# A change to a kernel

A Trainium2 kernel in Tile for eight cores. Each change is traced through the code before it is run; then its result is given, and at the end why.

## The inputs

From the reference program:

~~~python
kernel_name = 'mk_metaformer_d1_conv_nchw96_cbf418'
~~~

The reference program's inputs, by name, type and shape, before any split over the cores:

~~~text
x: bfloat16 [4, 96, 256, 256]
L0_conv_Wv: bfloat16 [96, 96]
L0_conv_bv: bfloat16 [96]
L0_conv_Wqk: bfloat16 [192, 96]
L0_conv_bqk: bfloat16 [192]
L0_conv_Wm1: bfloat16 [2, 256]
L0_conv_bm1: bfloat16 [256]
L0_conv_Wm2: bfloat16 [256, 3]
L0_conv_bm2: bfloat16 [3]
L0_conv_Wdw: bfloat16 [96, 1, 5, 5]
L0_conv_bdw: bfloat16 [96]
L0_conv_Wp: bfloat16 [96, 96]
L0_conv_bp: bfloat16 [96]
L0_ffn_W1: bfloat16 [384, 96]
L0_ffn_b1: bfloat16 [384]
L0_ffn_W2: bfloat16 [96, 384]
L0_ffn_b2: bfloat16 [96]
~~~

## The kernel

This version passes the check below. Parts that the changes do not touch are left out, as marked.

~~~python
import numpy as np
import concourse.bass as bass
from concourse import mybir
from concourse.replica_groups import get_cc_xor_peer_info
BF = mybir.dt.bfloat16
F16 = mybir.dt.float16
F32 = mybir.dt.float32
I16 = mybir.dt.int16
ALU = mybir.AluOpType
ACT = mybir.ActivationFunctionType
AX = mybir.AxisListType
C = 96
HID = 384
NB = 16
T = 2048
SCALE = 32.0 ** -0.5
CHUNKS = [(s,) for s in range(16)]
EARLY = {"x", "sqa", "rb", "vc", "q", "k", "vt", "P", "am", "av", "ar", "at", "rf", "rbf", "Rb"}
MAGIC = 1.5 * 2.0 ** 31
def input_shard_spec():
    return {"x": (("core_a", "core_b"), None, None, None)}
def _consts():
# ... lines 23 to 25 left out
    rel = np.stack([np.repeat(v, 15), np.tile(v, 15)]).astype(np.float32)
# ... lines 27 to 38 left out
def kernel(tc, ins, outs):
# ... lines 40 to 53 left out
    with es:
        cp = es.enter_context(tc.tile_pool(name="consts", bufs=1))
        pp = es.enter_context(tc.tile_pool(name="psum", bufs=1, space=bass.MemoryType.PSUM))
        dp = es.enter_context(tc.tile_pool(name="dram", bufs=1, space=bass.MemoryType.DRAM))
        def W(shape, dt, tag, bufs=1):
            return (wpb if tag in EARLY else pools["late"]).tile(shape, dt, name=tag, tag=tag, bufs=bufs)
        def PS(tag="mm", bufs=3, shape=(128, 512), dt=F32):
            return pp.tile(list(shape), dt, name=tag, tag=tag, bufs=bufs)
        ident = cp.tile([128, 128], BF, name="ident")
        idf16 = cp.tile([128, 128], F16, name="idf16")
        sel = cp.tile([128, 16, 32], BF, name="sel")
        flag = cp.tile([128, 1], F32, name="flag")
        nflag = cp.tile([128, 1], F32, name="nflag")
        ones = cp.tile([128, 1], BF, name="ones")
        pools = {}
        wpb = es.enter_context(tc.tile_pool(name="early", bufs=1))
        def load_rows(dst, i0, n):
            xi = x[0]
            if i0 + n <= 126:
                nc.sync.dma_start(dst, xi[:, bass.ds(hh * 128 + (2 + i0), n), :])
            elif i0 >= 126:
                nc.sync.dma_start(dst, xi[:, bass.ds(hh * (-128) + (128 + i0 - 126), n), :])
            else:
                k = 126 - i0
                load_rows(dst[:, 0:k], i0, k)
                load_rows(dst[:, k:n], 126, n - k)
# ... lines 80 to 83 left out
        stage_pool = tc.tile_pool(name="stage", bufs=1)
        sp = stage_pool.__enter__()
        idst = sp.tile([128, 128], F32, name="idst")
# ... lines 87 to 93 left out
        for nm, key, bkey, r0 in (("q", "L0_conv_Wqk", "L0_conv_bqk", 0), ("k", "L0_conv_Wqk", "L0_conv_bqk", 96), ("v", "L0_conv_Wv", "L0_conv_bv", 0)):
            raw = sp.tile([C, C], BF, name="raw" + nm)
            nc.sync.dma_start(raw[:], ins[key][r0:r0 + C, :])
            s = sp.tile([C, 1], F32, name="rs" + nm)
            nc.vector.tensor_reduce(s[:], raw[:], AX.X, ALU.add)
            nc.vector.tensor_scalar(s[:], s[:], -1.0 / C, None, op0=ALU.mult)
            cen = sp.tile([C, C], F16, name="cen" + nm)
# ... lines 101 to 103 left out
            w = cp.tile([128, C], F16, name="wT" + nm)
            nc.vector.memset(w[C:128, :], 0.0)
            nc.vector.tensor_copy(w[:C, :], ps[:])
            br = sp.tile([C + 1, C], BF, name="br" + nm)
# ... lines 108 to 110 left out
        rawp = sp.tile([C, C], BF, name="rawp")
# ... lines 112 to 114 left out
        wpT = cp.tile([128, C], BF, name="wpT")
        nc.vector.memset(wpT[C:128, :], 0.0)
        nc.vector.tensor_copy(wpT[:C, :], ps[:])
        bdw = sp.tile([C, 1], BF, name="bdw")
        nc.sync.dma_start(bdw[:], ins["L0_conv_bdw"][:].rearrange("(o a) -> o a", a=1))
        bpr = sp.tile([C, 1], BF, name="bpr")
# ... lines 121 to 123 left out
        cvec = cp.tile([C, 1], F32, name="cvec")
        nc.vector.tensor_tensor(cvec[:], ps[:], bpr[:], op=ALU.add)
        def q_mul_tile(dst_f16, src):
            nc.vector.tensor_copy(dst_f16, src)
            nc.vector.tensor_scalar(dst_f16.bitcast(I16), dst_f16.bitcast(I16), MAGIC, MAGIC, op0=ALU.add, op1=ALU.subtract)
        w1T = cp.tile([128, HID], F16, name="w1T")
        nc.vector.memset(w1T[C:128, :], 0.0)
        w2T = cp.tile([128, 3, C], F16, name="w2T")
        for i in range(3):
            r = sp.tile([128, C], BF, name="w1r%d" % i)
            nc.sync.dma_start(r[:], ins["L0_ffn_W1"][i * 128:(i + 1) * 128, :])
            rq = sp.tile([128, C], F16, name="w1q%d" % i)
# ... lines 136 to 139 left out
        r = sp.tile([C, HID], BF, name="w2r")
        nc.sync.dma_start(r[:], ins["L0_ffn_W2"][:, :])
        rq = sp.tile([C, HID], F16, name="w2q")
# ... lines 143 to 147 left out
        b1 = cp.tile([128, 3], F32, name="b1")
        b2 = cp.tile([C, 1], F32, name="b2")
        b1r = sp.tile([128, 3], BF, name="b1r")
        nc.sync.dma_start(b1r[:], ins["L0_ffn_b1"][:].rearrange("(i p) -> p i", p=128))
        b1h = sp.tile([128, 4], F16, name="b1h")
        nc.vector.tensor_copy(b1h[:, 0:3], b1r[:])
        b2r = sp.tile([C, 1], BF, name="b2r")
# ... lines 155 to 160 left out
        relt = sp.tile([2, 225], F32, name="relt")
        nc.sync.dma_start(relt[:], d_rel[:, :])
        wm1r = sp.tile([2, 256], BF, name="wm1r")
        nc.sync.dma_start(wm1r[:], ins["L0_conv_Wm1"][:, :])
        wm1 = sp.tile([2, 256], F32, name="wm1")
        nc.vector.tensor_copy(wm1[:], wm1r[:])
        bm1r = sp.tile([128, 2], BF, name="bm1r")
        nc.sync.dma_start(bm1r[:], ins["L0_conv_bm1"][:].rearrange("(i p) -> p i", p=128))
        bm1 = sp.tile([128, 2], F32, name="bm1")
        nc.vector.tensor_copy(bm1[:], bm1r[:])
        wm2r = sp.tile([128, 2, 3], BF, name="wm2r")
        nc.sync.dma_start(wm2r[:], ins["L0_conv_Wm2"][:, :].rearrange("(i p) h -> p i h", p=128))
        wm2 = sp.tile([128, 2, 3], F16, name="wm2")
        nc.vector.tensor_copy(wm2[:], wm2r[:])
        bm2r = sp.tile([128, 3], BF, name="bm2r")
        nc.sync.dma_start(bm2r[:], ins["L0_conv_bm2"][:].partition_broadcast(128))
        hid = sp.tile([128, 2, 15, 15], F32, name="hid")
        for i in range(2):
            ps = PS(shape=(128, 225))
            nc.tensor.matmul(ps[:], wm1[:, i * 128:(i + 1) * 128], relt[:], start=True, stop=True)
            nc.scalar.activation(hid[:, i].rearrange("p a b -> p (a b)"), ps[:], ACT.Relu, bias=bm1[:, i:i + 1])
        h8 = sp.tile([128, 2, 2, 8, 15, 8], F16, name="h8")
        for b0 in range(8):
            nc.vector.tensor_copy(h8[:, 0, :, b0], hid[:, :, :, b0:b0 + 8])
            nc.vector.tensor_tensor(h8[:, 1, :, b0], hid[:, :, :, b0:b0 + 8], h8[:, 0, :, b0], op=ALU.subtract)
        mc = sp.tile([128, 64], F32, name="mc")
        mr_ = sp.tile([128, 64], F32, name="mr_")
        nc.sync.dma_start(mc[:], d_samec[:, :])
        nc.sync.dma_start(mr_[:], d_diffr[:, :])
        BT = cp.tile([128, 4, 3, 64], F16, name="BT")
        def bias_table():
            psb = PS(shape=(64, 64, 3))
            for n in range(64):
                ny, nx = n // 8, n % 8
                for i in range(4):
                    nc.tensor.matmul(psb[:, n, :], h8[:, i // 2, i % 2, 7 - nx, 7 - ny:15 - ny, :].rearrange("p a b -> p (a b)"), wm2[:, i % 2, :], start=(i == 0), stop=(i == 3))
            bsum = sp.tile([128, 64, 3], F32, name="bsum")
            nc.vector.tensor_tensor(bsum[:64], psb[:], bm2r[:64].unsqueeze(1).to_broadcast([64, 64, 3]), op=ALU.add)
            psb = PS(shape=(128, 64, 3))
            nc.tensor.matmul(psb[64:128].rearrange("p n h -> p (n h)"), idst[:64, :64], bsum[:64].rearrange("p n h -> p (n h)"), start=True, stop=True)
            nc.vector.tensor_copy(bsum[64:128], psb[64:128])
            bh = sp.tile([128, 3, 64], F32, name="bh")
            bt3 = sp.tile([128, 3, 64], F32, name="bt3")
            rowf = sp.tile([128, 64], F32, name="rowf")
            nc.vector.tensor_scalar(rowf[:], mr_[:], flag[:, 0:1], None, op0=ALU.mult)
            nc.vector.tensor_scalar(rowf[:], rowf[:], -1.0, 1.0, op0=ALU.mult, op1=ALU.add)
            nc.vector.tensor_copy(bh[:], bsum[:].rearrange("p n h -> p h n"))
            b3 = [128, 3, 64]
            both = sp.tile([128, 64], F32, name="both")
            nc.vector.tensor_tensor(both[:], mc[:], rowf[:], op=ALU.mult)
            nc.vector.tensor_scalar(BT[:, 0], bh[:], 1.0 / SCALE, None, op0=ALU.mult)
            nc.vector.tensor_tensor(both[:], both[:], rowf[:], op=ALU.subtract)
            nc.vector.tensor_scalar(both[:], both[:], 100.0 / SCALE, None, op0=ALU.mult)
            nc.vector.tensor_scalar(mc[:], mc[:], 100.0 / SCALE, -100.0 / SCALE, op0=ALU.mult, op1=ALU.add)
            nc.vector.tensor_scalar(rowf[:], rowf[:], 100.0, -100.0, op0=ALU.mult, op1=ALU.add)
            nc.vector.tensor_tensor(bt3[:], bh[:], rowf[:].unsqueeze(1).to_broadcast(b3), op=ALU.add)
            nc.vector.tensor_scalar(BT[:, 2], bt3[:], 1.0 / SCALE, None, op0=ALU.mult)
            nc.vector.tensor_copy(BT[:, 1], mc[:].unsqueeze(1).to_broadcast(b3))
            nc.vector.tensor_copy(BT[:, 3], both[:].unsqueeze(1).to_broadcast(b3))
        sels = sp.tile([128, 16, 32], F32, name="sels")
        nc.sync.dma_start(sels[:].rearrange("p a b -> p (a b)"), d_sel[:, :])
        nc.vector.tensor_copy(sel[:], sels[:])
        wdr = sp.tile([C, 5, 5], BF, name="wdr")
        nc.sync.dma_start(wdr[:].rearrange("c a b -> c (a b)"), ins["L0_conv_Wdw"][:, 0, :, :].rearrange("c a b -> c (a b)"))
        Z = [dp.tile([C, 6, 20, 16, 2], BF, name="Zd%d" % i) for i in range(2)]
        def put_z(i, w):
            wi = sp.tile([C, 6, 20, 16, 2], BF, name="wi%d" % i)
            for pq in range(2):
                nc.vector.tensor_copy(wi[:, :, :, :, pq], w[:, pq:pq + 6])
            nc.sync.dma_start(Z[i][:].rearrange("c d r s q -> c (d r s q)"), wi[:].rearrange("c d r s q -> c (d r s q)"))
        wz = sp.tile([C, 7, 20, 16], BF, name="wz")
# ... lines 232 to 239 left out
        CW = cp.tile([128, 3, 32, 128], BF, name="CWt")
        def load_cw(zt, r0, r1, g0=0, g1=32):
            for c_ in range(3):
                for par in range(2):
                    p0 = c_ * 40 + par
                    for t in range(3):
                        d = 3 - 2 * (t - 1) - par
                        m0 = c_ * 32
                        src = zt[:, d, r0:r1].rearrange("(g c) r s q -> c r g (s q)", c=3)[c_]
                        nc.sync.dma_start(CW[p0 + 2 * r0:p0 + 2 * r1 - 1:2, t, g0:g1, m0:m0 + 32], src[:, g0:g1])
        def late_taps():
            wl = sp.tile([C, 7, 20, 16], BF, name="wl")
            nc.vector.tensor_copy(wl[:].rearrange("c d r s -> c (d r s)"), wz[:].rearrange("c d r s -> c (d r s)"))
            for (r, s) in ((14, 10), (14, 11), (15, 11), (12, 12), (13, 12), (13, 13)):
                nc.vector.tensor_scalar(wl[:, :, r, s], wl[:, :, r, s], nflag[:C, 0:1], None, op0=ALU.mult)
            wfl = sp.tile([C, 5, 5], F32, name="wfl")
            nc.vector.tensor_scalar(wfl[:], wdr[:], flag[:C, 0:1], None, op0=ALU.mult)
            for (r, s, dy) in ((12, 10, 4), (11, 11, 4), (12, 11, 3), (15, 12, 1), (16, 12, 0), (15, 13, 0)):
                for dx in range(5):
                    d = 5 - dx
                    nc.vector.tensor_tensor(wl[:, d, r, s:s + 1], wl[:, d, r, s:s + 1], wfl[:, dy, dx:dx + 1], op=ALU.add)
            put_z(1, wl)
            stage_pool.__exit__(None, None, None)
            pools["late"] = es.enter_context(tc.tile_pool(name="late", bufs=1, reuse_waits="tile"))
        Vd = dp.tile([C, 132, 2, 130], BF, name="Vd")
        CVd = [dp.tile([C, 16, 2, 128], BF, name="CVd%d" % u) for u in range(8)]
        r1d = [dp.tile([16, 128], F16, name="r1d%d" % s) for s in range(17)]
        r2d = [dp.tile([16, 128], F16, name="r2d%d" % s) for s in range(16)]
        Rd = [dp.tile([C, 64], BF, name="Rd%d" % s) for s in range(16)]
        chunk_of = {b: c for c, bs in enumerate(CHUNKS) for b in bs}
        mine = [nc.dram_tensor("mine%d" % c, [C, len(bs) * T], BF) for c, bs in enumerate(CHUNKS)]
        every = [nc.dram_tensor("every%d" % c, [8, C, len(bs) * T], BF) for c, bs in enumerate(CHUNKS)]
        mhalf = cp.tile([128, 16], F32, name="mhalf")
        nc.vector.memset(mhalf[:], -0.5)
        xs_t = [cp.tile([128, T], F16, name="xs%d" % i) for i in range(2)]
        ao_t = [cp.tile([128, 8, 256], BF, name="ao%d" % i) for i in range(5)]
        cv_t = [cp.tile([128, 8, 2, 128], BF, name="cv%d" % i) for i in range(1)]
        xe = cp.tile([128, 1024], F16, name="xe")
        tt_t = [cp.tile([128, T], F16, name="tt%d" % i) for i in range(2)]
        ci_t = cp.tile([128, 32, 130], BF, name="ci")
        for t_ in xs_t + [xe]:
            nc.gpsimd.memset(t_[C:128, :].bitcast(F32), 0.0)
            nc.gpsimd.memset(t_[C:C + 1, :], 1.0)
        def clear_pads():
            nc.gpsimd.memset(CW[:].rearrange("p a b c -> p (a b c)").bitcast(F32), 0.0)
            nc.gpsimd.memset(ci_t[96:128].rearrange("p a b -> p (a b)").bitcast(F32), 0.0)
            for t_ in ao_t:
                nc.gpsimd.memset(t_[C:128].rearrange("p a b -> p (a b)").bitcast(F32), 0.0)
            for t_ in cv_t:
                nc.gpsimd.memset(t_[C:128].rearrange("p a b c -> p (a b c)").bitcast(F32), 0.0)
            for t_ in tt_t:
                nc.gpsimd.memset(t_[C:128, :].bitcast(F32), 0.0)
        cen = cp.tile([C, C], F16, name="cen")
        nc.vector.tensor_scalar(cen[:], idf16[:C, :C], 1.0 / C, None, op0=ALU.subtract)
        def evac(e, o, i):
            if e == "v":
                nc.vector.tensor_copy(o, i)
            else:
                nc.scalar.activation(o, i, ACT.Copy)
        class Stats:
            def __init__(self, xt, sq, nch, eps, dtile, tag):
                self.__dict__.update(xt=xt, sq=sq, nch=nch, eps=eps, dt=dtile, tag=tag)
            def mm(self):
                self.st = st = PS(shape=(128, 2, self.nch))
                for c in range(self.nch):
                    sl = slice(c * 128, (c + 1) * 128)
                    nc.tensor.matmul(st[:, 0, c:c + 1], self.xt[:, sl], ones[:C, :], start=True, stop=True)
                    nc.tensor.matmul(st[:, 1, c:c + 1], self.sq[:, sl], ones[:C, :], start=True, stop=True)
            def small(self):
                nch, tag, st = self.nch, self.tag, self.st
                m = W([128, 16], F32, tag + "m", 2)
                v = W([128, 16], F32, tag + "v", 2)
                self.rr = rr = W([128, 32], F16, tag + "r", 2)
                nc.vector.tensor_scalar(m[:, :nch], st[:, 0, :], 1.0 / C, None, op0=ALU.mult)
                nc.vector.tensor_tensor(v[:, :nch], m[:, :nch], m[:, :nch], op=ALU.mult)
                nc.vector.scalar_tensor_tensor(v[:, :nch], st[:, 1, :], 1.0 / C, v[:, :nch], op0=ALU.mult, op1=ALU.subtract)
                nc.vector.tensor_scalar(v[:, :nch], v[:, :nch], 0.0, self.eps, op0=ALU.max, op1=ALU.add)
                nc.gpsimd.tensor_tensor(rr[:, :nch], v[:, :nch], mhalf[:, :nch], op=ALU.pow)
            def fin(self):
                k = self.nch
                tp = PS(shape=(32, 128), dt=F16)
                nc.tensor.transpose(tp[:k, :], self.rr[:, :k], idf16[:])
                ts = W([32, 128], F16, self.tag + "t", 2)
                nc.vector.tensor_copy(ts[:k, :], tp[:k, :])
                nc.sync.dma_start(self.dt[0:k, :], ts[:k, :])
        def vtile():
            vc = W([C, 2216], BF, "vc", 1)
            def view(o):
                return vc[:, o:o + 2080].rearrange("c (r q i) -> c r q i", q=2, i=130)
            return vc, view
        def v_store(vc, view, n, dst_rows):
            nc.gpsimd.tensor_copy(view(0)[:, :n, :, 1:3], view(129)[:, :n, :, 0:2])
            v = view(0)
            nc.gpsimd.tensor_copy(v[:, :n, 0, 0:1], v[:, :n, 0, 2:3])
            nc.gpsimd.tensor_copy(v[:, :n, 1, 0:1], v[:, :n, 1, 1:2])
            nc.gpsimd.tensor_copy(v[:, :n, 0, 129:130], v[:, :n, 0, 128:129])
            nc.gpsimd.tensor_copy(v[:, :n, 1, 129:130], v[:, :n, 1, 127:128])
            for (i0, k0, m) in dst_rows:
                nc.gpsimd.dma_start(Vd[:, i0:i0 + m].rearrange("c r q i -> c (r q i)"), vc[:, k0 * 260:(k0 + m) * 260])
        class Ln1:
            def __init__(self, loads, nrows, dtile, xs):
                self.n = nrows * 256
                self.dt, self.xs, self.nrows = dtile, xs, nrows
                if loads[0][1] - 2 in (0, 8):
                    self.xt = first_x[(loads[0][1] - 2) // 8]
                    return
                self.xt = W([C, T], BF, "x", 3)
                xv = self.xt[:, :self.n].rearrange("c (r w) -> c r w", w=256)
                for (k, i0, m) in loads:
                    load_rows(xv[:, k:k + m], i0, m)
            def square(self):
                sq = W([C, T], BF, "sqa", 1)
                nc.gpsimd.tensor_tensor(sq[:, :self.n], self.xt[:, :self.n], self.xt[:, :self.n], op=ALU.mult)
                self.st = Stats(self.xt, sq, self.n // 128, 1e-6, self.dt, "a")
            def fin(self):
                self.st.fin()
                self.rb = rb = W([C, T], F16, "rb", 2)
                nch = self.n // 128
                nc.sync.dma_start(rb[:, :self.n], self.dt[0:nch, :].rearrange("a b -> (a b)").partition_broadcast(C))
            def apply(self):
                n = self.n
                x3 = self.xt[:, :n].rearrange("c (r w) -> c r w", w=256)
                r3 = self.rb[:, :n].rearrange("c (r w) -> c r w", w=256)
                o3 = self.xs[:C, :n].rearrange("c (w r x) -> c r w x", w=32, x=8)
                def win(a):
                    return a[:, :, 4:252].rearrange("c r (w x) -> c r w x", x=8)
                nc.vector.tensor_tensor(o3[:, :, 0:31, :], win(x3), win(r3), op=ALU.mult)
                nc.vector.tensor_tensor(o3[:, :, 31, 0:4], x3[:, :, 252:256], r3[:, :, 252:256], op=ALU.mult)
                nc.vector.tensor_tensor(o3[:, :, 31, 4:8], x3[:, :, 0:4], r3[:, :, 0:4], op=ALU.mult)
        class Edge(Ln1):
            def __init__(self):
                Ln1.__init__(self, ((0, 0, 2), (2, 130, 2)), 4, r1d[16], xe)
            def v(self):
                vc, view = vtile()
                for k in range(2):
                    ps = PS(shape=(C, 512))
                    nc.tensor.matmul(ps[:].rearrange("c (r w x) -> c r w x", r=2, x=8), wT["v"][:], self.xs[:, 0:1024].rearrange("c (w r x) -> c r w x", w=32, x=8)[:, 2 * k:2 * k + 2], start=True, stop=True)
                    evac("a", view(3)[:, 2 * k:2 * k + 2, :, 0:128].rearrange("c r q i -> c r i q"), ps[:].rearrange("c (r i q) -> c r i q", r=2, q=2))
                v_store(vc, view, 4, ((0, 0, 2), (130, 2, 2)))
        class Band(Ln1):
            def __init__(self, s):
                self.s = s
                self.qkt = [None, None]
                Ln1.__init__(self, ((0, 2 + 8 * s, 8),), 8, r1d[s], xs_t[s % 2])
            def qk(self, hf):
                qk = self.qkt[hf] = {}
                for nm in ("q", "k"):
                    t_ = W([C, 1024], BF, nm, 2)
                    for e in range(2):
                        ps = PS(shape=(C, 512))
                        nc.tensor.matmul(ps[:], wT[nm][:], self.xs[:, hf * 1024 + e * 512:hf * 1024 + (e + 1) * 512], start=True, stop=True)
                        evac("a", t_[:, e * 512:(e + 1) * 512], ps[:])
                        yield
                    qk[nm] = t_
            def vpoly(self):
                xw = self.xs[:].rearrange("c (w r x) -> c r w x", w=32, x=8)
                vc, view = vtile()
                for k in range(4):
                    ps = PS(shape=(C, 512))
                    nc.tensor.matmul(ps[:].rearrange("c (r w x) -> c r w x", r=2, x=8), wT["v"][:], xw[:, 2 * k:2 * k + 2], start=True, stop=True)
                    evac("a", view(3)[:, 2 * k:2 * k + 2, :, 0:128].rearrange("c r q i -> c r i q"), ps[:].rearrange("c (r i q) -> c r i q", r=2, q=2))
                    yield
                v_store(vc, view, 8, ((2 + 8 * self.s, 0, 8),))
            def vtok(self):
                self.vt = vt = W([128, 16, C], BF, "vt", 2)
                for j0 in range(0, 16, 5):
                    nj = min(5, 16 - j0)
                    ps = PS(shape=(128, 5, C))
                    for j in range(nj):
                        nc.tensor.matmul(ps[:, j, :], self.xs[:, (j0 + j) * 128:(j0 + j + 1) * 128], wT["v"][:], start=True, stop=True)
                    evac("v", vt[:, j0:j0 + nj, :], ps[:, :nj, :])
                    yield
            def scores(self, hf):
                if hf == 0:
                    self.P = W([128, 3, 16, 64], BF, "P", 2)
                P, qk = self.P, self.qkt[hf]
                sps = [PS("s", 3, shape=(128, 8, 64)) for _ in range(3)]
                e0 = 2 if self.s == NB - 1 else 0
                for h in range(3):
                    nc.tensor.matmul(sps[h][:], idf16[:], BT[:, e0, h, :].unsqueeze(1).to_broadcast([128, 8, 64]), start=True, stop=False, skip_group_check=True)
                    if hf == 1:
                        nc.tensor.matmul(sps[h][:, 7], idf16[:], BT[:, e0 + 1, h, :], start=False, stop=False, skip_group_check=True)
                yield
                for j in range(8):
                    if j == 4:
                        yield
                    for w2 in range(2):
                        c0 = (2 * j + w2) * 64
                        for h in range(3):
                            nc.tensor.matmul(sps[h][w2 * 64:(w2 + 1) * 64, j, :], qk["k"][32 * h:32 * h + 32, c0:c0 + 64],
                                             qk["q"][32 * h:32 * h + 32, c0:c0 + 64], start=False, stop=True, skip_group_check=True)
                for h in range(3):
                    nc.scalar.activation(P[:, h, hf * 8:hf * 8 + 8, :], sps[h][:], ACT.Exp, scale=SCALE)
                yield
            def sums(self):
                P, s = self.P, self.s
                Rp = PS("pv", 2, shape=(C, 64))
                for j in range(16):
                    for h in range(3):
                        nc.tensor.matmul(Rp[32 * h:32 * h + 32, :], sel[:, j, :], P[:, h, j, :], start=(j == 0), stop=(j == 15), tile_position=(0, 32 * h))
                rf = W([C, 64], F32, "rf", 2)
                nc.vector.reciprocal(rf[:], Rp[:])
                rbf = W([C, 64], BF, "rbf", 2)
                nc.vector.tensor_copy(rbf[:], rf[:])
                nc.sync.dma_start(Rd[s][:, :], rbf[:])
                self.Rb = Rb = W([C, 32, 64], BF, "Rb", 2)
                nc.sync.dma_start(Rb[:].rearrange("p a b -> p (a b)"), Rd[s][:, :].rearrange("(h w) n -> h (w n)", h=3).unsqueeze(1).to_broadcast([3, 32, T]))
            def pv(self, hf):
                P, vt, Rb = self.P, self.vt, self.Rb
                self.ao = ao_t[self.s % 5]
                ao = self.ao[:C]
                for _ in range(1):
# ... lines 452 to 461 left out
                    for w2 in range(2):
                        x0 = hf * 128 + w2 * 8 + 4
                        nj = 7 if (hf == 1 and w2 == 1) else 8
                        rb = Rb[:].rearrange("c (a t) n -> c a t n", t=2)[:, hf * 8:hf * 8 + 8, w2, :]
                        uu = u[w2][:]
                        uv = uu.rearrange("c j (r x) -> c j r x", x=8)
                        rv = rb.rearrange("c j (r x) -> c j r x", x=8)
                        ap0 = ao[:, :, x0:x0 + 8]
                        oap = bass.AP(ap0.tensor, ap0.offset, [list(ap0.ap[0]), [16, nj], list(ap0.ap[1]), list(ap0.ap[2])])
                        nc.vector.tensor_tensor(oap, uv[:, 0:nj], rv[:, 0:nj], op=ALU.mult)
                        if nj == 7:
                            u7 = uu[:, 7, :].rearrange("c (r x) -> c r x", x=8)
                            r7 = rb[:, 7, :].rearrange("c (r x) -> c r x", x=8)
                            nc.vector.tensor_tensor(ao[:, :, 252:256], u7[:, :, 0:4], r7[:, :, 0:4], op=ALU.mult)
                            nc.vector.tensor_tensor(ao[:, :, 0:4], u7[:, :, 4:8], r7[:, :, 4:8], op=ALU.mult)
            def proj_load(self):
                s = self.s
                self.cv = cv_t[0]
                cv = self.cv[:C]
                u, r0 = s // 2, (s % 2) * 8
                nc.sync.dma_start(cv.rearrange("c r q i -> c (r q i)"), CVd[u][:, r0:r0 + 8].rearrange("c r q i -> c (r q i)"))
            def res_load(self):
                s = self.s
                self.xr = xr = W([C, T], BF, "xr", 1)
                load_rows(xr[:].rearrange("c (r w) -> c r w", w=256), 2 + 8 * s, 8)
            def proj(self):
                ao, cv, xr = self.ao, self.cv, self.xr
                self.x1 = x1 = W([C, T], F16, "x1", 3)
                for k in range(4):
                    ps = PS(shape=(C, 512))
                    nc.tensor.matmul(ps[:], wpT[:], ao[:, 2 * k:2 * k + 2, :].rearrange("c r w -> c (r w)"), start=True, stop=False)
                    nc.tensor.matmul(ps[:].rearrange("c (r i q) -> c r i q", r=2, q=2), wpT[:], cv[:, 2 * k:2 * k + 2].rearrange("c r q i -> c r i q"), start=False, stop=True)
                    sl = slice(k * 512, (k + 1) * 512)
                    nc.vector.scalar_tensor_tensor(x1[:, sl], ps[:], cvec[:, 0:1], xr[:, sl], op0=ALU.add, op1=ALU.add)
                    yield
                sq = W([C, T], BF, "sqb", 1)
                nc.gpsimd.tensor_tensor(sq[:], x1[:], x1[:], op=ALU.mult)
                self.st2 = Stats(x1, sq, 16, 1e-5, r2d[self.s], "b")
            def fin2(self):
                self.st2.fin()
                self.rm = rm = W([C, T], F16, "rm", 2)
                nc.sync.dma_start(rm[:], r2d[self.s][:, :].rearrange("a b -> (a b)").partition_broadcast(C))
            def ln2(self):
                x1, rm = self.x1, self.rm
                self.tt = tt_t[self.s % 2]
                tt = self.tt[:C]
                for k in range(4):
                    sl = slice(k * 512, (k + 1) * 512)
                    ps = PS(shape=(C, 512))
                    nc.tensor.matmul(ps[:], cen[:], x1[:, sl], start=True, stop=True)
                    nc.vector.tensor_tensor(tt[:, sl], ps[:], rm[:, sl], op=ALU.mult)
                    yield
                nc.vector.tensor_scalar(tt.bitcast(I16), tt.bitcast(I16), MAGIC, MAGIC, op0=ALU.add, op1=ALU.subtract)
                self.y = [None, None]
            def ffn1(self, k):
                self.y[k] = y = W([128, 3, 1024], F16, "y", 2)
                for i in range(3):
                    for e in range(2):
                        sl = slice(k * 1024 + e * 512, k * 1024 + (e + 1) * 512)
                        ps = PS(shape=(128, 512))
                        nc.tensor.matmul(ps[:], w1T[:, i * 128:(i + 1) * 128], self.tt[:, sl], start=True, stop=True)
                        evac("a", y[:, i, e * 512:(e + 1) * 512], ps[:])
                        yield
                    nc.vector.tensor_scalar(y[:, i], y[:, i], b1[:, i:i + 1], 0.0, op0=ALU.add, op1=ALU.max)
                    nc.vector.tensor_scalar(y[:, i].bitcast(I16), y[:, i].bitcast(I16), MAGIC, MAGIC, op0=ALU.add, op1=ALU.subtract)
            def ffn2(self, k):
                if k == 0:
                    self.z = W([C, T], F16, "z", 1)
                y, z, x1 = self.y[k], self.z, self.x1
                for e in range(2):
                    ps = PS(shape=(C, 512))
                    for i in range(3):
                        nc.tensor.matmul(ps[:], w2T[:, i, :], y[:, i, e * 512:(e + 1) * 512], start=(i == 0), stop=(i == 2))
                    evac("a", z[:, k * 1024 + e * 512:k * 1024 + (e + 1) * 512], ps[:])
                    yield
                if k == 1:
                    nc.vector.tensor_scalar(z[:], z[:], b2[:, 0:1], None, op0=ALU.add)
                    ob = x1[:].bitcast(BF)
                    nc.gpsimd.tensor_tensor(ob, x1[:], z[:], op=ALU.add)
                    c = chunk_of[self.s]
                    o = self.s - CHUNKS[c][0]
                    nc.gpsimd.dma_start(mine[c][:, o * T:(o + 1) * T], ob)
                    nc.gpsimd.dma_start(out[0, :, 4 + 8 * self.s:12 + 8 * self.s, :].rearrange("c r w -> c (r w)"), ob)
        cvs = {}
        def conv_load(u):
            for c_ in range(3):
                src = Vd[:, 16 * u:16 * u + 20].rearrange("(g c) r q i -> c (r q) g i", c=3)[c_]
                nc.sync.dma_start(ci_t[c_ * 40:c_ * 40 + 40, :, :], src)
        def conv(u, g0, g1):
            if g0 == 0:
                cvs[u] = W([C, 32, 128], BF, "co", 1)
            co = cvs[u]
            for g4 in range(g0, g1):
                ps = PS(shape=(128, 4, 128))
                for gg in range(4):
                    g = g4 * 4 + gg
                    for t in range(3):
                        nc.tensor.matmul(ps[:, gg, :], CW[:, t, g, :], ci_t[:, g, t:t + 128], start=(t == 0), stop=(t == 2))
                    if gg == 1:
                        yield
                evac("a", co[:, g4 * 4:g4 * 4 + 4, :], ps[:C])
                yield
            if g1 == 8:
                for c_ in range(3):
                    dst = CVd[u][:].rearrange("(g c) r q i -> c (r q) g i", c=3)[c_]
                    nc.sync.dma_start(dst, co[c_ * 32:c_ * 32 + 32, :, :])
        bands = {}
        def B(s):
            return bands.get(s)
        def run(*gens):
            gens = [g for g in gens if g is not None]
            while gens:
                for g in list(gens):
                    try:
                        next(g)
                    except StopIteration:
                        gens.remove(g)
        def step(t):
            b1_, b2_ = B(t + 1), B(t + 2)
            b0, bp, bf = B(t), B(t - 4), B(t - 5)
            u, odd = (t - 2) // 2, t % 2
            cg = 4 * odd
            def cv(k):
                return conv(u, cg + k, cg + k + 1) if 0 <= u < 8 else None
            def of(b, f, *a):
                return getattr(b, f)(*a) if b else None
            if 0 <= t + 3 < NB and not B(t + 3):
                bands[t + 3] = Band(t + 3)
            run(of(b1_, "qk", 0), cv(0))
            hook(t, 0)
            run(of(b1_, "vpoly"), of(bp, "proj"))
            nb = B(t - 3)
            if nb:
                nb.res_load()
            if b2_:
                b2_.st.mm()
            run(of(b1_, "scores", 0), of(bf, "ln2"))
            if b2_:
                b2_.st.small()
            hook(t, 1)
            run(of(b1_, "qk", 1), of(b1_, "vtok"), cv(1))
            if b2_:
                b2_.fin()
            run(of(bf, "ffn1", 0), cv(2), cv(3))
            if odd and 0 <= u + 1 < 8:
                conv_load(u + 1)
            if u == 6:
                load_cw(Z[1], 11, 17, 16 * odd, 16 * odd + 16)
            if bp:
                bp.st2.mm()
            hook(t, 2)
            run(of(b1_, "scores", 1), of(b0, "pv", 0))
            if bp:
                bp.st2.small()
            run(of(bf, "ffn1", 1), of(b0, "pv", 1))
            if B(t + 3):
                B(t + 3).square()
            hook(t, 3)
            run(of(bf, "ffn2", 0))
            if nb:
                nb.proj_load()
            if bp:
                bp.fin2()
            if b1_:
                b1_.sums()
            run(of(bf, "ffn2", 1))
            if b2_:
                b2_.apply()
        def store(c, r):
            n, r0 = len(CHUNKS[c]) * 8, 132 * (r % 2) + 4 * (1 - r % 2) + 8 * CHUNKS[c][0]
            m = min(n, 256 - r0)
            for (a, k0, k1) in ((r0, 0, m), (0, m, n)):
                if k1 > k0:
                    nc.gpsimd.dma_start(out[r // 2, :, a:a + k1 - k0, :].rearrange("c r w -> c (r w)"), every[c][r][:, k0 * 256:k1 * 256])
        def comm(send, recv, piece):
            if send is None and recv is None:
                return
            for arm in tc.SwitchCoreId([mybir.EngineType.Pool], n=128):
                r = arm.logical % 8
                if r == 0:
                    if recv is None:
                        cc.wait_entry_barrier(synchronizes=[every[send][:, :, :]])
                        continue
                    if piece == 0:
                        cc.wait_inc(cc.sems[recv], 80, acquire=[every[recv][:, :, :]])
                    for r_ in range(2 * piece, 2 * piece + 2):
                        if r_:
                            store(recv, r_)
                elif send is not None:
                    p = get_cc_xor_peer_info(arm.logical, r)
                    cc.remote_dma(every[send][r], mine[send][:, :], remote_sem=cc.sems[send], pid=p.peer_pid,
                                  routing_id=p.peer_routing_id, dma_engine_mask=p.peer_dma_mask)
        def hook(t, piece):
            c = t - 6
            send = c if piece == 0 and 0 <= c < NB else None
            recv = c - 1 if 0 <= c - 1 < NB else None
            comm(send, recv, piece)
        with tc.collective(replica_groups=[list(range(8))], sems=len(CHUNKS), shared_outs=[e[:, :, :] for e in every]) as cc:
            with tc.manual_schedule(engines={mybir.EngineType.PE, mybir.EngineType.Activation, mybir.EngineType.DVE, mybir.EngineType.Pool, mybir.EngineType.SP}):
                for t in range(-3, NB + 5):
                    step(t)
                    if t == -3:
                        bands[1] = Band(1)
                    if t == -2:
                        bias_table()
                        ed = Edge()
                        clear_pads()
                        load_cw(Z[0], 0, 20)
                        ed.square()
                    if t == -1:
                        ed.st.mm()
                        ed.st.small()
                        ed.fin()
                    if t == 0:
                        ed.apply()
                        ed.v()
                        late_taps()
                for t in (NB + 5, NB + 6):
                    for k in range(4):
                        hook(t, k)
~~~

## The check

Each version is built for the chip and then run in the instruction-level simulator with its race detector on. The run must end, and the outputs must be finite and agree with the reference within bounds. A version can fail by a data race, a semaphore race, a deadlock, NaN or inf, wrong values, a read of memory that it has not written, or a refusal by the build. The simulator fills memory that was never written with NaN and refuses most reads of bytes that still belong to an earlier tile. Tile gives a tile its slot at its first write; tiles of one tag take their slots in the order in which the code first writes them, while other ready work may be reordered; a deadlock over slots is found when the kernel is built.

## Change 1, to the kernel above

~~~diff
--- before.py
+++ after.py
@@ -187,7 +187,7 @@
         mr_ = sp.tile([128, 64], F32, name="mr_")
         nc.sync.dma_start(mc[:], d_samec[:, :])
         nc.sync.dma_start(mr_[:], d_diffr[:, :])
-        BT = cp.tile([128, 4, 3, 64], F16, name="BT")
+        EB = cp.tile([128, 4, 3, 64], BF, name="EB")
         def bias_table():
             psb = PS(shape=(64, 64, 3))
             for n in range(64):
@@ -208,15 +208,11 @@
             b3 = [128, 3, 64]
             both = sp.tile([128, 64], F32, name="both")
             nc.vector.tensor_tensor(both[:], mc[:], rowf[:], op=ALU.mult)
-            nc.vector.tensor_scalar(BT[:, 0], bh[:], 1.0 / SCALE, None, op0=ALU.mult)
-            nc.vector.tensor_tensor(both[:], both[:], rowf[:], op=ALU.subtract)
-            nc.vector.tensor_scalar(both[:], both[:], 100.0 / SCALE, None, op0=ALU.mult)
-            nc.vector.tensor_scalar(mc[:], mc[:], 100.0 / SCALE, -100.0 / SCALE, op0=ALU.mult, op1=ALU.add)
-            nc.vector.tensor_scalar(rowf[:], rowf[:], 100.0, -100.0, op0=ALU.mult, op1=ALU.add)
-            nc.vector.tensor_tensor(bt3[:], bh[:], rowf[:].unsqueeze(1).to_broadcast(b3), op=ALU.add)
-            nc.vector.tensor_scalar(BT[:, 2], bt3[:], 1.0 / SCALE, None, op0=ALU.mult)
-            nc.vector.tensor_copy(BT[:, 1], mc[:].unsqueeze(1).to_broadcast(b3))
-            nc.vector.tensor_copy(BT[:, 3], both[:].unsqueeze(1).to_broadcast(b3))
+            nc.scalar.activation(EB[:, 0].rearrange("p h n -> p (h n)"), bh[:].rearrange("p h n -> p (h n)"), ACT.Exp)
+            for i, m_ in ((1, mc), (2, rowf), (3, both)):
+                nc.vector.tensor_scalar(m_[:], m_[:], 100.0, -100.0, op0=ALU.mult, op1=ALU.add)
+                nc.vector.tensor_tensor(bt3[:], bh[:], m_[:].unsqueeze(1).to_broadcast(b3), op=ALU.add)
+                nc.scalar.activation(EB[:, i].rearrange("p h n -> p (h n)"), bt3[:].rearrange("p h n -> p (h n)"), ACT.Exp)
         sels = sp.tile([128, 16, 32], F32, name="sels")
         nc.sync.dma_start(sels[:].rearrange("p a b -> p (a b)"), d_sel[:, :])
         nc.vector.tensor_copy(sel[:], sels[:])
@@ -266,14 +262,12 @@
         r1d = [dp.tile([16, 128], F16, name="r1d%d" % s) for s in range(17)]
         r2d = [dp.tile([16, 128], F16, name="r2d%d" % s) for s in range(16)]
         Rd = [dp.tile([C, 64], BF, name="Rd%d" % s) for s in range(16)]
-        chunk_of = {b: c for c, bs in enumerate(CHUNKS) for b in bs}
-        mine = [nc.dram_tensor("mine%d" % c, [C, len(bs) * T], BF) for c, bs in enumerate(CHUNKS)]
         every = [nc.dram_tensor("every%d" % c, [8, C, len(bs) * T], BF) for c, bs in enumerate(CHUNKS)]
         mhalf = cp.tile([128, 16], F32, name="mhalf")
         nc.vector.memset(mhalf[:], -0.5)
         xs_t = [cp.tile([128, T], F16, name="xs%d" % i) for i in range(2)]
         ao_t = [cp.tile([128, 8, 256], BF, name="ao%d" % i) for i in range(5)]
-        cv_t = [cp.tile([128, 8, 2, 128], BF, name="cv%d" % i) for i in range(1)]
+        cv_t = [cp.tile([128, 8, 2, 128], BF, name="cv%d" % i) for i in range(2)]
         xe = cp.tile([128, 1024], F16, name="xe")
         tt_t = [cp.tile([128, T], F16, name="tt%d" % i) for i in range(2)]
         ci_t = cp.tile([128, 32, 130], BF, name="ci")
@@ -414,12 +408,6 @@
                     self.P = W([128, 3, 16, 64], BF, "P", 2)
                 P, qk = self.P, self.qkt[hf]
                 sps = [PS("s", 3, shape=(128, 8, 64)) for _ in range(3)]
-                e0 = 2 if self.s == NB - 1 else 0
-                for h in range(3):
-                    nc.tensor.matmul(sps[h][:], idf16[:], BT[:, e0, h, :].unsqueeze(1).to_broadcast([128, 8, 64]), start=True, stop=False, skip_group_check=True)
-                    if hf == 1:
-                        nc.tensor.matmul(sps[h][:, 7], idf16[:], BT[:, e0 + 1, h, :], start=False, stop=False, skip_group_check=True)
-                yield
                 for j in range(8):
                     if j == 4:
                         yield
@@ -427,9 +415,16 @@
                         c0 = (2 * j + w2) * 64
                         for h in range(3):
                             nc.tensor.matmul(sps[h][w2 * 64:(w2 + 1) * 64, j, :], qk["k"][32 * h:32 * h + 32, c0:c0 + 64],
-                                             qk["q"][32 * h:32 * h + 32, c0:c0 + 64], start=False, stop=True, skip_group_check=True)
+                                             qk["q"][32 * h:32 * h + 32, c0:c0 + 64], start=True, stop=True)
                 for h in range(3):
                     nc.scalar.activation(P[:, h, hf * 8:hf * 8 + 8, :], sps[h][:], ACT.Exp, scale=SCALE)
+                    e0 = 2 if self.s == NB - 1 else 0
+                    nj = 8 if hf == 0 else 7
+                    p1 = P[:, h, hf * 8:hf * 8 + nj, :]
+                    nc.vector.tensor_tensor(p1, p1, EB[:, e0, h, :].unsqueeze(1).to_broadcast([128, nj, 64]), op=ALU.mult)
+                    if hf == 1:
+                        p2 = P[:, h, 15, :]
+                        nc.vector.tensor_tensor(p2, p2, EB[:, e0 + 1, h, :], op=ALU.mult)
                 yield
             def sums(self):
                 P, s = self.P, self.s
@@ -476,7 +471,7 @@
                             nc.vector.tensor_tensor(ao[:, :, 0:4], u7[:, :, 4:8], r7[:, :, 4:8], op=ALU.mult)
             def proj_load(self):
                 s = self.s
-                self.cv = cv_t[0]
+                self.cv = cv_t[self.s % 2]
                 cv = self.cv[:C]
                 u, r0 = s // 2, (s % 2) * 8
                 nc.sync.dma_start(cv.rearrange("c r q i -> c (r q i)"), CVd[u][:, r0:r0 + 8].rearrange("c r q i -> c (r q i)"))
@@ -486,7 +481,7 @@
                 load_rows(xr[:].rearrange("c (r w) -> c r w", w=256), 2 + 8 * s, 8)
             def proj(self):
                 ao, cv, xr = self.ao, self.cv, self.xr
-                self.x1 = x1 = W([C, T], F16, "x1", 3)
+                self.x1 = x1 = W([C, T], F16, "x1", 4)
                 for k in range(4):
                     ps = PS(shape=(C, 512))
                     nc.tensor.matmul(ps[:], wpT[:], ao[:, 2 * k:2 * k + 2, :].rearrange("c r w -> c (r w)"), start=True, stop=False)
@@ -538,9 +533,6 @@
                     nc.vector.tensor_scalar(z[:], z[:], b2[:, 0:1], None, op0=ALU.add)
                     ob = x1[:].bitcast(BF)
                     nc.gpsimd.tensor_tensor(ob, x1[:], z[:], op=ALU.add)
-                    c = chunk_of[self.s]
-                    o = self.s - CHUNKS[c][0]
-                    nc.gpsimd.dma_start(mine[c][:, o * T:(o + 1) * T], ob)
                     nc.gpsimd.dma_start(out[0, :, 4 + 8 * self.s:12 + 8 * self.s, :].rearrange("c r w -> c (r w)"), ob)
         cvs = {}
         def conv_load(u):
@@ -576,89 +568,106 @@
                         next(g)
                     except StopIteration:
                         gens.remove(g)
+        def proj_step(p):
+            return 16 if p in (12, 13) else 17 if p > 13 else p + 4
+        def ffn_step(p):
+            return proj_step(p) + 1
+        def conv_parts(t):
+            if t == 16:
+                return [(7, 0, 8)]
+            u, odd = (t - 2) // 2, t % 2
+            return [(u, 4 * odd, 4 * odd + 4)] if 0 <= u < 7 else []
         def step(t):
-            b1_, b2_ = B(t + 1), B(t + 2)
-            b0, bp, bf = B(t), B(t - 4), B(t - 5)
-            u, odd = (t - 2) // 2, t % 2
-            cg = 4 * odd
+            b0, b1_, b2_ = B(t), B(t + 1), B(t + 2)
+            bps = [bands[p] for p in range(NB) if proj_step(p) == t]
+            bfs = [bands[p] for p in range(NB) if ffn_step(p) == t]
+            nbs = [bands[p] for p in range(NB) if proj_step(p) == t + 1]
+            pieces = [(u, g, g + 1) for (u, g0, g1) in conv_parts(t) for g in range(g0, g1)]
+            per = len(pieces) // 4
             def cv(k):
-                return conv(u, cg + k, cg + k + 1) if 0 <= u < 8 else None
+                return seq(*[conv(*a) for a in pieces[per * k:per * (k + 1)]])
+            def seq(*gens):
+                for g in gens:
+                    if g is not None:
+                        yield from g
             def of(b, f, *a):
                 return getattr(b, f)(*a) if b else None
+            def each(bs, f, *a):
+                return seq(*[getattr(b, f)(*a) for b in bs])
             if 0 <= t + 3 < NB and not B(t + 3):
                 bands[t + 3] = Band(t + 3)
+            if b2_:
+                b2_.st.mm()
+                b2_.st.small()
             run(of(b1_, "qk", 0), cv(0))
             hook(t, 0)
-            run(of(b1_, "vpoly"), of(bp, "proj"))
-            nb = B(t - 3)
-            if nb:
-                nb.res_load()
+            run(of(b1_, "vpoly"), each(bps, "proj"))
+            for b in nbs:
+                b.res_load()
             if b2_:
-                b2_.st.mm()
-            run(of(b1_, "scores", 0), of(bf, "ln2"))
-            if b2_:
-                b2_.st.small()
+                b2_.fin()
+            run(of(b1_, "scores", 0), each(bfs, "ln2"))
             hook(t, 1)
             run(of(b1_, "qk", 1), of(b1_, "vtok"), cv(1))
-            if b2_:
-                b2_.fin()
-            run(of(bf, "ffn1", 0), cv(2), cv(3))
-            if odd and 0 <= u + 1 < 8:
-                conv_load(u + 1)
-            if u == 6:
-                load_cw(Z[1], 11, 17, 16 * odd, 16 * odd + 16)
-            if bp:
-                bp.st2.mm()
+            run(each(bfs, "ffn1", 0), seq(cv(2), cv(3)))
+            if t % 2 and 0 <= t - 1 <= 14:
+                conv_load((t - 1) // 2)
+            if t in (14, 15):
+                load_cw(Z[1], 11, 17, 16 * (t % 2), 16 * (t % 2) + 16)
+            for b in bps:
+                b.st2.mm()
             hook(t, 2)
             run(of(b1_, "scores", 1), of(b0, "pv", 0))
-            if bp:
-                bp.st2.small()
-            run(of(bf, "ffn1", 1), of(b0, "pv", 1))
+            for b in bps:
+                b.st2.small()
+            if b2_:
+                b2_.apply()
+            run(each(bfs, "ffn1", 1), of(b0, "pv", 1))
             if B(t + 3):
                 B(t + 3).square()
             hook(t, 3)
-            run(of(bf, "ffn2", 0))
-            if nb:
-                nb.proj_load()
-            if bp:
-                bp.fin2()
+            run(each(bfs, "ffn2", 0))
+            for b in nbs:
+                b.proj_load()
             if b1_:
                 b1_.sums()
-            run(of(bf, "ffn2", 1))
-            if b2_:
-                b2_.apply()
+            run(each(bfs, "ffn2", 1))
+            for b in bps:
+                b.fin2()
         def store(c, r):
             n, r0 = len(CHUNKS[c]) * 8, 132 * (r % 2) + 4 * (1 - r % 2) + 8 * CHUNKS[c][0]
             m = min(n, 256 - r0)
             for (a, k0, k1) in ((r0, 0, m), (0, m, n)):
                 if k1 > k0:
                     nc.gpsimd.dma_start(out[r // 2, :, a:a + k1 - k0, :].rearrange("c r w -> c (r w)"), every[c][r][:, k0 * 256:k1 * 256])
-        def comm(send, recv, piece):
-            if send is None and recv is None:
+        entered = []
+        def comm(sends, recvs, piece):
+            if not sends and not recvs:
                 return
             for arm in tc.SwitchCoreId([mybir.EngineType.Pool], n=128):
                 r = arm.logical % 8
                 if r == 0:
-                    if recv is None:
-                        cc.wait_entry_barrier(synchronizes=[every[send][:, :, :]])
-                        continue
-                    if piece == 0:
-                        cc.wait_inc(cc.sems[recv], 80, acquire=[every[recv][:, :, :]])
-                    for r_ in range(2 * piece, 2 * piece + 2):
-                        if r_:
-                            store(recv, r_)
-                elif send is not None:
-                    p = get_cc_xor_peer_info(arm.logical, r)
-                    cc.remote_dma(every[send][r], mine[send][:, :], remote_sem=cc.sems[send], pid=p.peer_pid,
-                                  routing_id=p.peer_routing_id, dma_engine_mask=p.peer_dma_mask)
+                    if not entered:
+                        cc.wait_entry_barrier(synchronizes=[every[0][:, :, :]])
+                    for c in recvs:
+                        if piece == 0:
+                            cc.wait_inc(cc.sems[c], 80, acquire=[every[c][:, :, :]])
+                        for r_ in range(2 * piece, 2 * piece + 2):
+                            if r_:
+                                store(c, r_)
+                for c in sends:
+                    if r:
+                        p = get_cc_xor_peer_info(arm.logical, r)
+                        cc.remote_dma(every[c][r], bands[c].x1[:].bitcast(BF), remote_sem=cc.sems[c], pid=p.peer_pid,
+                                      routing_id=p.peer_routing_id, dma_engine_mask=p.peer_dma_mask)
+            entered.append(1)
         def hook(t, piece):
-            c = t - 6
-            send = c if piece == 0 and 0 <= c < NB else None
-            recv = c - 1 if 0 <= c - 1 < NB else None
-            comm(send, recv, piece)
+            sends = [p for p in range(NB) if ffn_step(p) + 1 == t] if piece == 0 else []
+            recvs = [p for p in range(NB) if ffn_step(p) + 2 == t]
+            comm(sends, recvs, piece)
         with tc.collective(replica_groups=[list(range(8))], sems=len(CHUNKS), shared_outs=[e[:, :, :] for e in every]) as cc:
             with tc.manual_schedule(engines={mybir.EngineType.PE, mybir.EngineType.Activation, mybir.EngineType.DVE, mybir.EngineType.Pool, mybir.EngineType.SP}):
-                for t in range(-3, NB + 5):
+                for t in range(-3, NB + 3):
                     step(t)
                     if t == -3:
                         bands[1] = Band(1)
@@ -676,6 +685,6 @@
                         ed.apply()
                         ed.v()
                         late_taps()
-                for t in (NB + 5, NB + 6):
+                for t in (NB + 3, NB + 4):
                     for k in range(4):
                         hook(t, k)
~~~

### Trace

1. The diff, hunk by hunk.
   - `BT` (F16, [128,4,3,64]) becomes `EB` (BF, same shape). It is filled by four ACT `Exp` writes from `bh` and `bt3`.
   - `chunk_of` and `mine` are removed, and `cv_t` goes from 1 to 2 tiles.
   - `scores` drops the bias matmuls on the three "s" banks. Each score matmul becomes `start=True, stop=True`, and P is multiplied by `EB` on DVE.
   - `proj_load` picks `cv_t[self.s % 2]`, tag "x1" goes from 3 to 4 buffers, and the DMA into `mine` goes.
   - `step` is rewritten with `proj_step`, `ffn_step` and lists `bps`, `bfs`, `nbs`. Statistics, `apply`, `conv` and `conv_load` move.
   - `comm` takes lists, and `remote_dma` reads `bands[c].x1` directly. The barrier is keyed on `entered`.
   - The loops end at step 18, with hooks for 19 and 20.

2. Bias table. Before, column group 7 in half 1 received `BT[e0]+BT[e0+1]`, that is bh+100·mc−100, or bh+100·both−100 for the last band. Now `EB[1]` = exp(bh+100·mc−100), `EB[2]` uses `rowf` and `EB[3]` uses `both`. Is `both` formed before `mc` and `rowf` change? Yes: `both[:], mc[:], rowf[:]` precedes the loop. `p1` covers 7 groups in half 1 and `p2` covers group 15 with `EB[e0+1]`, so the product matches. Who writes `EB` first? `bias_table()` runs after step(-2), and `scores` first runs in step(-1) for band 0. The order is right.

3. Score matmuls. The Trainium skill's PSUM page says a first matmul clears the written-bits of its bank over the quadrants it writes, but not the data. Each [64,64] block is now one complete matmul with nothing added later, so clearing neighbours' bits loses no sum. Head h reads rows 32h and writes its own tile `sps[h]`, so different row tiles keep to different banks.

4. Space, per partition, padded to 32 bytes.
   - consts: 5376 through `EB`, `CW` 24576, `mhalf` 64, `xs` 8192, `ao` 20480, `cv` 8192, `xe` 2048, `tt` 8192, `ci` 8320, `cen` 192. Total 85632.
   - early: x 12288, sqa 4096, rb 8192, vc 4448, q and k 8192, vt 6144, P 12288, small statistics 896, rf and rbf 768, Rb 8192. Total 65504.
   - late: xr 4096, x1 16384, sqb 4096, statistics 896, rm 8192, y 12288, z 4096, co 8192. Total 58240.
   - The sum is 209376 against about 212,800 (about 208 KiB). The printed tiles fit with about 3,400 bytes spare; tiles in left-out lines are not counted.

5. The new send source. Band p is finished on Pool in step `ffn_step(p)` and sent at hook 0 of the next step. Slot reuse with four buffers: x1[12] and x1[13], written in step 16, follow x1[8] (sent at 14) and x1[9] (sent at 15). In step 17, x1[14] follows x1[10] (sent at 16), and x1[15] follows x1[11], sent at hook(17,0), which precedes the `proj` run. No first write precedes its predecessor's send in code order. The shape [96, 2048] matches `every[c][r]`. The count of 80 fits seven senders as 3·16+4·8 if masks have those widths; the mask values are not printed, and the two leading dims of 96 are unchanged.

6. Barrier. The first `comm` with work is hook(6,0), with sends [0] and no receives, so core 0 waits once on `every[0]` exactly as before. `entered` is appended after the arms, so every arm sees the same state. The waits for bands 14 and 15 fall at hook 20, which the final loop reaches.

7. Pairs of bands. `proj_step` gives 12→16, 13→16, 14→17, 15→17. `ffn_step` gives 12, 13→17 and 14, 15→18. Steps 16 to 18 therefore run some phases for two bands. Which tags lack buffers for two?

8. Tag "xr" has one buffer (`W([C, T], BF, "xr", 1)`). At t=15, `nbs` is [12, 13] and `for b in nbs: b.res_load()` writes xr[12], then xr[13]. The second write needs the slot back, which comes only after `proj` of band 12 reads xr[12] in step 16. That `proj` also needs `cv` of band 12, loaded by `proj_load` on the same SP queue later in step 15. If SP keeps code order under `manual_schedule`, xr[13] waits for proj(12), proj(12) waits for the cv load, and that load sits behind xr[13]. This is a cycle. Would freedom to move later ready DMAs ahead break it? It could, so a cycle independent of that freedom is sought next.

9. Tag "y" has two buffers (`W([128, 3, 1024], F16, "y", 2)`). At t=17, `bfs` is [12, 13]. `run(each(bfs, "ffn1", 0), ...)` writes y12_0 and y13_0, filling both slots. `run(each(bfs, "ffn1", 1), ...)` then writes y12_1, which needs y12_0 released. The reader of y12_0 is `ffn2(0)` of band 12, in the later line `run(each(bfs, "ffn2", 0))`.

10. Can that `ffn2` be moved ahead? Its `ps = PS(shape=(C, 512))` has tag "mm" with three buffers, and tiles of one tag are first written in code order. The `ffn1(1)` runs of bands 12 and 13 have 6+6 "mm" tiles ahead of it. The first three are filled by matmuls; their evacuations write y12_1, which has no slot, so none is released. The `ffn2` matmul can get no bank until those go. So y12_1 waits for the ffn2 read, and that read waits for banks held by ffn1's evacuations. Reordering other work does not open this cycle.

11. Does the former schedule have this shape? One band per step wrote y_0 and y_1 and then read both, which fits two slots; the pairing is what makes a third live.

12. Tag "z", one buffer: `each(bfs, "ffn2", 0)` writes z12 and then z13, while z12 is last read in `ffn2(1)` of band 12, later. This is a further inversion in the same step, and step 18 repeats "y" and "z" for 14 and 15. By contrast "rm", "bm", "br" and "bt" have two buffers and hold exactly two bands.

13. Weighing. The mask algebra, matmul flags, printed space and x1 reuse close. The slot cycle on "y" with "mm" at step 17 holds on every schedule, and "xr" at step 15 is met earlier if SP follows code order. Either leaves instructions waiting on each other, which the build's slot allocation is expected to find before any value is computed. The forecast is a deadlock.

Verdict before the run: it deadlocks (chance of passing: 4 in 100).

### Result

The version deadlocked.

~~~text
concourse.bass_interp.DeadlockException: Deadlock detected!
Tile xr_11921 (needed by I-11922, InstDMACopy from kernel.py::73) is waiting for a slot of tag 'xr' (without tag= or offset=, a tile's tag is its name) of pool 'late' (bufs=1); all of that tag's slots are held by xr_11919.
If the tiles on a line above must be live at the same time, raise bufs= for their tag or give some of them another tag.
Core 0, ins I-12031, InstDMACopy from kernel.py::559 deadlocked waiting for instruction I-11922, InstDMACopy from kernel.py::73 to start in instruction I-12031
Core 0, ins I-12032, InstDMACopy from kernel.py::559 deadlocked waiting for instruction I-12031, InstDMACopy from kernel.py::559 to start in instruction I-12032
Core 0, ins I-12033, InstDMACopy from kernel.py::559 deadlocked waiting for instruction I-12032, InstDMACopy from kernel.py::559 to start in instruction I-12033
Core 0, ins I-12039, InstDMACopy from kernel.py::541 deadlocked waiting for instruction I-12033, InstDMACopy from kernel.py::559 to start in instruction I-12039
Core 0, ins I-12040, InstDMACopy from kernel.py::541 deadlocked waiting for instruction I-12039, InstDMACopy from kernel.py::541 to start in instruction I-12040
Core 0, ins I-12041, InstDMACopy from kernel.py::541 deadlocked waiting for instruction I-12040, InstDMACopy from kernel.py::541 to start in instruction I-12041
Core 0, ins I-12042, InstDMACopy from kernel.py::245 deadlocked waiting for instruction I-12041, InstDMACopy from kernel.py::541 to start in instruction I-12042
Core 0, ins I-12043, InstDMACopy from kernel.py::245 deadlocked waiting for instruction I-12042, InstDMACopy from kernel.py::245 to start in instruction I-12043
Core 0, ins I-12044, InstDMACopy from kernel.py::245 deadlocked waiting for instruction I-12043, InstDMACopy from kernel.py::245 to start in instruction I-12044
Core 0, ins I-12045, InstDMACopy from kernel.py::245 deadlocked waiting for instruction I-12044, InstD
~~~

## Trying a fix

Step 8 found it: xr_11919 is band 12's residual, xr_11921 band 13's, and I-11922 is its load. On SP, I-12031 and the later loads queue behind it, band 12's `proj_load` among them. Steps 9, 10 and 12 name "y" and "z"; "sqb" is inverted likewise.

~~~diff
--- before.py
+++ after.py
@@ -602,6 +602,11 @@
             run(of(b1_, "qk", 0), cv(0))
             hook(t, 0)
-            run(of(b1_, "vpoly"), each(bps, "proj"))
-            for b in nbs:
+            run(of(b1_, "vpoly"), each(bps[:1], "proj"))
+            for a, b in zip(bps, bps[1:]):
+                a.st2.mm()
+                a.st2.small()
+                b.res_load()
+                run(b.proj())
+            for b in nbs[:1]:
                 b.res_load()
             if b2_:
@@ -610,27 +615,32 @@
             hook(t, 1)
             run(of(b1_, "qk", 1), of(b1_, "vtok"), cv(1))
-            run(each(bfs, "ffn1", 0), seq(cv(2), cv(3)))
+            run(each(bfs[:1], "ffn1", 0), seq(cv(2), cv(3)))
             if t % 2 and 0 <= t - 1 <= 14:
                 conv_load((t - 1) // 2)
             if t in (14, 15):
                 load_cw(Z[1], 11, 17, 16 * (t % 2), 16 * (t % 2) + 16)
-            for b in bps:
+            for b in bps[-1:]:
                 b.st2.mm()
             hook(t, 2)
             run(of(b1_, "scores", 1), of(b0, "pv", 0))
-            for b in bps:
+            for b in bps[-1:]:
                 b.st2.small()
             if b2_:
                 b2_.apply()
-            run(each(bfs, "ffn1", 1), of(b0, "pv", 1))
+            run(each(bfs[:1], "ffn1", 1), of(b0, "pv", 1))
             if B(t + 3):
                 B(t + 3).square()
             hook(t, 3)
-            run(each(bfs, "ffn2", 0))
+            run(each(bfs[:1], "ffn2", 0))
             for b in nbs:
                 b.proj_load()
             if b1_:
                 b1_.sums()
-            run(each(bfs, "ffn2", 1))
+            run(each(bfs[:1], "ffn2", 1))
+            for b in bfs[1:]:
+                for k in range(2):
+                    run(b.ffn1(k))
+                for k in range(2):
+                    run(b.ffn2(k))
             for b in bps:
                 b.fin2()
~~~

Each pair stays in its step, but its second band writes "xr", "sqb", "y" and "z" only after the first band's last readers in code order. Two "y" slots and one of each other suffice, and no space is added to the counted 209376 bytes. Single bands keep their order. The remaining risk is a fault hidden so far: the direct send from `x1`, its slot release after the send, or uncounted space. Chance of passing: 72 in 100.

The patched version passed the check.

The run confirms that the reordered steps cure the fault, simulated and not on a chip. They give up the early load of the second band's `xr` and the interleaving of the pair's phases. "sqb is inverted likewise" holds for the order alone: its Pool write waits for PE's `st2.mm`, which needs no later Pool work, so that hunk may be extra order. No hunk was tested alone. I-12031 to I-12033, at line 559, are not loads but the stores of `co` into `CVd[6]`, which band 12's `proj_load` reads; the printed message breaks off before that load, whose place behind them is read from the code. `ed.square()` keeps the same order on "sqa".

## Why change 1 failed

A tile's first write waits until a slot of its tag is free, as the message says, and under `manual_schedule` the SP queue does not let a later DMA pass one that waits. Before change 1 each step loaded one band's `xr`, after the code had issued the previous band's `proj`, so one slot sufficed and the wait pointed only to earlier work.

On a chip. The build stops while the instructions are being ordered, so no program exists and nothing reaches a chip.

The trace in hindsight. One statement is false, without bearing on the verdict: step 1 says that `conv_load` moves. Both versions load block `(t - 1) // 2` at odd `t` from 1 to 15, after the run that holds `ffn1` 0, `cv(2)` and `cv(3)`; of the convolution's matmuls, the second half of block 7 moves, from step 17 to step 16.

Step 8 decided it: "xr[13] waits for proj(12), proj(12) waits for the cv load". Its doubt, whether SP keeps code order, is settled by the message.

Step 13 leaned more on the "y" cycle at step 17, which no run showed, since the failing one stopped earlier. The patched version orders band 13's `ffn1` after band 12's `ffn2(1)`, so two "y" tiles and one "z" suffice. Step 4's total of 209376 recounts correctly for the printed tiles and is unchanged by the patch. Step 5's split of 80 over the senders rested on masks that are not printed.

To carry over. When a schedule starts running two bands in one step, count for every tag the tiles live at once against its buffers. Check whether an instruction that waits for a slot stands, on its in-order queue, ahead of one that the slot's last reader needs, directly or through other instructions.
